# A change to a kernel

A Trainium2 kernel in raw Bass. Each change is traced through the code before it is run; then its result is given, and at the end why.

## The inputs

From the reference program:

~~~python
kernel_name = 'mk_hybrid_d2_jaxref_r8_256fc8'
~~~

The reference program's inputs, by name, type and shape:

~~~text
L0_attn_a_x: float32 [2, 1024, 128]
L0_attn_a_w_in: float32 [384, 128]
L0_attn_a_w_out: float32 [128, 128]
L0_attn_b_norm1_w: float32 [128]
L0_attn_b_norm2_w: float32 [128]
L0_attn_b_g_wq: float32 [128, 128]
L0_attn_b_g_kv_down: float32 [128, 32]
L0_attn_b_g_k_up: float32 [32, 32]
L0_attn_b_g_v_up: float32 [32, 32]
L0_attn_b_g_wo: float32 [128, 128]
L0_attn_b_l_wq: float32 [128, 128]
L0_attn_b_l_wk: float32 [128, 32]
L0_attn_b_l_wv: float32 [128, 32]
L0_attn_b_l_wo: float32 [128, 128]
L0_ffn_w_freq_real: float32 [128, 128]
L0_ffn_w_freq_imag: float32 [128, 128]
L0_ffn_bias: float32 [128]
L1_attn_a_W: float32 [128, 128]
L1_attn_a_b: float32 [128]
L1_attn_b_sf_w: float32 [128, 128]
L1_attn_b_sf_b: float32 [128]
L1_attn_b_mask: float32 [128, 128]
L1_attn_b_wq: float32 [128, 128]
L1_attn_b_bq: float32 [128]
L1_attn_b_wk: float32 [128, 128]
L1_attn_b_bk: float32 [128]
L1_attn_b_wv: float32 [128, 128]
L1_attn_b_bv: float32 [128]
L1_attn_b_wo: float32 [128, 128]
L1_attn_b_bo: float32 [128]
L1_attn_b_ff1_w: float32 [512, 128]
L1_attn_b_ff1_b: float32 [512]
L1_attn_b_ff2_w: float32 [128, 512]
L1_attn_b_ff2_b: float32 [128]
L1_attn_b_g1: float32 [128]
L1_attn_b_b1: float32 [128]
L1_attn_b_g2: float32 [128]
L1_attn_b_b2: float32 [128]
L1_attn_b_g3: float32 [128]
L1_attn_b_b3: float32 [128]
L1_ffn_input_ids: int32 [2, 64]
L1_ffn_gate_w: float32 [16, 128]
L1_ffn_gate_b: float32 [16]
L1_ffn_w13: float32 [16, 128, 128]
L1_ffn_w2: float32 [16, 128, 64]
L1_ffn_w13_s: float32 [128, 128]
L1_ffn_w2_s: float32 [128, 64]
~~~

## The kernel

This version passes the check below. Parts that the changes do not touch are left out, as marked.

~~~python
from contextlib import ExitStack
import numpy as np
import concourse.bass as bass
from concourse import mybir
F32 = mybir.dt.float32
BF16 = mybir.dt.bfloat16
BF16_NP = mybir.dt.np(BF16)
ALU = mybir.AluOpType
ACT = mybir.ActivationFunctionType
AX = mybir.AxisListType
B, S, E = 2, 1024, 128
T = B * S
CH = 512
NC = T // CH
CB = S // CH
P = 128
H, D = 16, E // 16
KVH = 4
G = 4
NG = H // G
KT = S // P
VW = 2 * D
ROWS = 9 * D
PAD = 64
SL = S + PAD
XROWS = 16
WIN_A, WIN_L = 64, 32
HB = P // 2
W_A, W_L = P + WIN_A, HB + WIN_L
NEG = -1e30
SCALE = float(1.0 / np.sqrt(np.float32(D)))
NE, INTER, TOPK = 16, 64, 4
ROUTE = 2.5
NPAIR = NE // 2
FF = 4 * E
NORMS = 13
LANE = 20
AW, AG, AL, AR = 0, 1, 2, 3
GQA = (False, True, True, False)
ROPE = (False, True, True, False)
U_AW, U_F0, U_AG, U_AL, U_F1, U_LOC, U_M0, U_SF, U_AR, U_FF, U_M1 = range(11)
OUT_WEIGHTS = ("a_wo", "g_wo", "l_wo", "r_wo")
DENSE = ("g_wq", "g_wqr", "l_wq", "l_wqr", "r_wq", "r_wk", "l_wk", "l_wkr")
WCOLS = [
    ("a_wq", 128), ("a_wk", 128), ("a_wv", 128), ("a_wo", 128),
    ("g_wq", 128), ("g_wqr", 128), ("g_wo", 128), ("g_kvd", 128), ("g_kup", 32), ("g_kupr", 32), ("g_vup", 32),
    ("l_wq", 128), ("l_wqr", 128), ("l_wk", 32), ("l_wkr", 32), ("l_wv", 32), ("l_wo", 128),
    ("f_re", 128), ("f_im", 128), ("loc_w", 128),
    ("sf_w", 128), ("sf_m", 128), ("r_wq", 128), ("r_wk", 128), ("r_wv", 128), ("r_wo", 128), ("r_bv", 128),
    ("ff1", FF), ("ff2", FF), ("gate_w", NE), ("gate_b", NE),
    ("w_gate", NPAIR * 128 + INTER), ("w_up", NPAIR * 128 + INTER), ("w_down", NPAIR * 128 + 128),
]
VCOLS = ["n1", "n2", "f_b", "loc_b", "sf_b", "r_bq", "r_bk", "r_bo", "ff1_b0", "ff1_b1", "ff1_b2", "ff1_b3",
         "ff2_b", "g1", "b1", "g2", "b2", "g3", "b3"]
CCOLS = [("dft_c", 128), ("dft_s", 128), ("dft_ns", 128), ("idft_c", 128), ("idft_ns", 128), ("ident", 128),
         ("center", 128), ("mean", 128), ("ones", 128), ("head", 128), ("offdiag", 128),
         ("sel_d", 2 * 32), ("per_head", P), ("dense", P), ("part", 2), ("by_head", P), ("keep", P), ("keep_s", P), ("band", W_L), ("group", G),
         ("near", P * (2 * KT - 1))]
BCOLS = [("ident", 128), ("band_q", 2 * W_A), ("band_a", 2 * W_A),
         ("spread", NPAIR * 128)]
def columns(spec):
    at, out = 0, {}
    for name, n in spec:
        out[name] = (at, at + n)
        at += n
    return out, at
WAT, WN = columns(WCOLS)
CAT, CN = columns(CCOLS)
BAT, BN = columns(BCOLS)
VAT = {name: i for i, name in enumerate(VCOLS)}
def build(nc, xt, wp, vp, cp, bp, rope_q, rope_k, bias_q, bias_k, out):
    ctx = ExitStack()
    with ctx:
        def sb(name, shape, dt):
            return ctx.enter_context(nc.sbuf_tensor(name, shape, dt))
        def sem(name):
            return ctx.enter_context(nc.semaphore(name))
        x = sb("x", [P, T], F32)
        hz = sb("hz", [P, G * (S + SL) // 2], F32)
        h, z = hz[:, 0:T], hz[:, T:2 * T]
# ... lines 81 to 84 left out
        eps = sb("eps", [P, 5], F32)
        fm = sb("fm", [P, 128], F32)
        g_kv = sb("g_kv", [P, 2 * P + KVH * D], F32)
        rq = sb("rq", [P, G * (S + SL) // 2], F32)
        rope = rq[:, 0:2 * S].rearrange("p (k s) -> p k s", k=2)
        qd = rq[:, 2 * S:2 * S + T + WIN_L]
        nsq = sb("nsq", [P, NC, CH], F32)
        nrr = sb("nrr", [P, NC, CH], F32)
        vbuf = sb("vbuf", [P, B * KT * H * VW], F32)
        aux = sb("aux", [P, 6 * CH], F32)
        mxq = sb("mxq", [P, B, G * KT], F32)
        mxt = aux[0:G * KT, 0:4 * P].rearrange("p (k i s) -> p k i s", k=2, i=2)
        mxp = aux[0:G * KT, 4 * P:7 * P].bitcast(BF16).rearrange("p (k i s) -> p k i s", k=2, i=3)
        stf = sb("stf", [P, B * G * (S + SL) // 2], F32)
        work = sb("work", [P, 16 * CH], F32)
        stacks = []
        for room in (stf[:, 0:G * (S + SL) // 2], stf[:, G * (S + SL) // 2:], rq[:], hz[:]):
            half = room.bitcast(BF16)
            stacks.append((half[:, 0:G * S].rearrange("p (g s) -> p g s", g=G),
                           half[:, G * S:].rearrange("p (g s) -> p g s", g=G)))
        rb = sb("rb", [P, 2], F32)
        wd = sb("wd", [P, len(DENSE), P], F32)
        prob = work[:].rearrange("p (s g w) -> p s g w", s=2, g=G)
        vd = vbuf[:, 0:B * KT * P].rearrange("p (t e) -> p t e", t=B * KT)
        vq = vbuf[:, B * KT * P:].rearrange("p (t r g c) -> p t r g c", t=B * KT, r=2, g=2)
        vr = vbuf[:, B * KT * P:].rearrange("p (k t h c) -> p k t h c", k=2, t=KT, h=G)
        kz = stf[:, 0:NG * T].rearrange("p (g t) -> p g t", g=NG)
        kn = z
        probs = work[:].rearrange("p (n h s) -> p n h s", n=4, h=G)
        half_out = [t[:].rearrange("p c s -> p (c s)") for t in (nsq, nrr)]
        guess, inverse = aux[:, 0:CH], aux[:, CH:2 * CH]
        nums = aux[:, 2 * CH:2 * CH + T]
        wbf = work[:, 0:12 * CH].bitcast(BF16).rearrange("p (t b i s) -> p t b i s", t=2, b=B, i=3)
        qf = work[:, 12 * CH:14 * CH].rearrange("p (m s) -> p m s", m=2)
        rem = work[:, 14 * CH:16 * CH].rearrange("p (m s) -> p m s", m=2)
        rope_t = work[:, 0:12 * CH].rearrange("p (m k s) -> p m k s", m=4, k=3)
        rcp = work[:, 0:12 * CH].rearrange("p (k c s) -> p k c s", k=3, c=NC)
        xtr = stf[:, 0:T]
        zr = stf[:, T:2 * T].rearrange("p (t d) -> p t d", t=B * KT)
        dacc = stf[:, 2 * T:3 * T]
        dloc = stf[:, 3 * T:4 * T]
        comb = stf[:, 0:T // 2].bitcast(BF16)
        moe = work[:, 0:12 * CH].rearrange("p (k m s) -> p k m s", k=6, m=2)
# ... lines 128 to 131 left out
        ps = ctx.enter_context(nc.psum_tensor("ps", [P, 8, CH], F32))
        def bank(i):
            return ps[:, i, :]
        def two(i):
            return ps[:, i:i + 2, :].rearrange("p a s -> p (a s)")
        def w_(name, rows=P):
            a, b = WAT[name]
            return wsb[0:rows, a:b]
        def d_(name):
            return wd[:, DENSE.index(name), :]
        def by_head(cols):
            return cols.rearrange("p (h g d) -> p h g d", h=G, g=NG)
        def shared_key(cols):
            return cols.rearrange("p (d g) -> p g d", d=D).unsqueeze(1).broadcast_to([P, G, NG, D])
        def c_(name, rows=P):
            a, b = CAT[name]
            return csb[0:rows, a:b]
        def b_(name):
            a, b = BAT[name]
            return bsb[:, a:b]
        def v_(name, rows=P):
            return vsb[0:rows, VAT[name]:VAT[name] + 1]
        def ch(t, c):
            return t[:, c * CH:(c + 1) * CH]
        scr_q = nc.dram_tensor("scr_q", (B, 3, NG, D, G, S), BF16, kind="Internal").ap()
        scr_k = nc.dram_tensor("scr_k", (B, NG, D, 3, G, SL), BF16, kind="Internal").ap()
# ... lines 158 to 255 left out
        GLOBAL_COUNTS = dict(mm=8, t=8, rot=8, sq=8, var=8, ln=8, r=8, q=4, kn=4, kz=10, v=4, vf=4, sc=144, ex=144, mk=40,
                             pv=72, oc=8, sel=2, whole=3, den=2, ld=2, r0=2, u=2, rv=2, each=4, o=4)
        WINDOW_COUNTS = dict(vf=4, vg=8, sc=64, ex=64, pv=16, oc=8, sel=2, whole=3, den=2, ld=2, r0=2, u=2, rv=2,
                             each=4, o=4)
        LOCAL_COUNTS = dict(GLOBAL_COUNTS, sc=32, ex=32, mk=16, pv=16, oe=4, oc=4)
        WAS = {a: {k: sum(n.get(k, 0) for n in (WINDOW_COUNTS, GLOBAL_COUNTS, LOCAL_COUNTS)[0:a]) for k in q}
# ... lines 262 to 265 left out
        w_s = sem("max_scores")
        w_m = sem("max_taken")
# ... lines 268 to 288 left out
        N_OF = {AW: 0, AG: 3, AL: 4, AR: 10}
        TWINS = {2: (3, 1e-6, 3), 8: (9, 1e-5, 4)}
        def second(n, c):
            return 4 * n + 4 * (c // 2) + c % 2 + 1
        def first(n, c):
            return second(n, c) + 2
        def normed(n, c):
            return second(n - 1, c) if n - 1 in TWINS else 4 * n + c + 1
        def centered_up_to(n, c):
            return 4 * (n - (n > 3) - (n > 4) - (n > 9)) + c + 1
        def squared_up_to(n, c):
            return 4 * (n - (n > 3) - (n > 9)) + c + 1
        EARLY = {AW: 3, AG: 3, AL: 2, AR: 3}
        COPIES = {AW: 8, AG: 8, AL: 4, AR: 8}
        def rows_of(a, late):
            return slice(32 * EARLY[a], P) if late else slice(0, 32 * EARLY[a])
        def pair(a, m):
            return 2 * ((m + (2 if a == AG else 0)) % 3)
        def wait_source(eng, n, c):
            s, k = nrm(n)[5]
            eng.wait_ge(s, 16 * NC if k is None else 4 * k + c + 1)
        def outputs(u, c):
            return 4 * (u - (u > U_LOC)) + c + 1
        def spread_bank(c, j):
            return 4 + (c + 1 + (c + j) % 2) % 4
        ROUTE_STEPS = 16
        SETS = [
# ... lines 316 to 320 left out
        NS = len(SETS)
        LAST = (max(i for i, s in enumerate(SETS) for t, q0, _, _ in s if q0 < CH), NS - 1)
        PASSES = [(b, g) for b in range(B) for g in range(NG)]
        def columns_of(g, ones):
            lo = D * (g % 2) + 2 * D * (g // 2 if not ones else 1 - g // 2)
            return slice(lo, lo + D)
        def diagonal(i):
            return [off for t, q0, _, off in SETS[i] if q0 == P * t]
        MASKED = [i for i in range(NS) if diagonal(i)]
        def masked_up_to(n):
            return n // NS * len(MASKED) + sum(i <= n % NS for i in MASKED)
        def diagonal_of(heads, i):
            d = diagonal(i)
            if len(d) == 1:
                return heads[:, :, 0:P].unsqueeze(2)
            return heads.rearrange("p h (k s) -> p h k s", s=P)[:, :, 0::d[1] // P, :]
        def set_of(i):
            return PASSES[i // NS] + (i % NS,)
        MAX_UNITS = 2 * KT
        MAX_AHEAD = 3 * KT
        @block.sync
        def _(sp):
# ... lines 343 to 352 left out
            def rope_load(i):
                sp.dma_start(rope, rope_q[i].rearrange("k p s -> p k s")).then_inc(s_rope, 16)
            def store_parts(b):
                for i in range(3):
                    for t in range(2):
                        done = 2 * (CB * b + CB - 1) + t + 1
                        sp.wait_ge([p_1, p_2, p_3][i], done)
                        if t:
                            to = scr_k[b, :, :, i].rearrange("g d h s -> (g d) h s")[:, :, PAD:SL]
                        else:
                            to = scr_q[b, i].rearrange("g d h s -> (g d h) s")
                        sp.dma_start(to, wbf[:, t, b, i]).then_inc(s_scr[b], 16)
                sp.wait_ge(s_scr[b], 16 * 6)
            def load(k):
# ... lines 367 to 379 left out
                for i in range(3):
                    sp.dma_start(ks[3 * D * i:3 * D * (i + 1)].rearrange("p h s -> p (h s)"), parts).then_inc(done, 16)
                sp.dma_start(ks[ROWS:ROWS + XROWS], bias_k[:, G * g:G * (g + 1), :]).then_inc(done, 16)
            def load_max(k):
                sp.wait_ge(w_n, 4 * (k + 1))
                for i in range(3):
                    r = ROWS + XROWS - 3 + i
                    sp.dma_start(stacks[k % 4][0][r:r + 1].rearrange("p g s -> p (g s)"), mxp[:, k % 2, i, :])\
                      .then_inc(w_l[k % 2], 16)
# ... lines 389 to 403 left out
            zeros = stf[0:B * NG * 3 * D // 2, 0:G * PAD].bitcast(BF16)
            sp.dma_start(scr_k.rearrange("b g d i h s -> (b g d i h) s")[:, 0:PAD], zeros).then_inc(s_pad, 16)
            sp.wait_ge(s_pad, 16)
            window_attention()
# ... lines 408 to 416 left out
        def _(pool):
            def third_parts():
                for m in range(2 * NC):
                    c, t = m // 2, m % 2
                    pool.wait_ge(p_2, m + 1)
                    part = wbf[:, t, c // CB, :, (c % CB) * CH:(c % CB + 1) * CH]
                    nc.gpsimd.tensor_tensor(part[:, 2], rem[:, t], part[:, 1], ALU.subtract).then_inc(p_3, 1)
            def reciprocal():
                for c in range(NC):
                    pool.wait_ge(d_0, c + 1)
                    nc.gpsimd.tensor_tensor(rcp[:, 1, c], ch(dloc, c), rcp[:, 0, c], ALU.mult).then_inc(d_u, 1)
            def set_value_columns(a):
                heads_own = a in (AW, AR)
                nc.gpsimd.memset(vbuf[:, B * KT * P:], 0.0).then_inc(s_vz, 1)
                pool.wait_ge(s_vz, {AW: 1, AG: 4, AR: 7}[a])
                for k in range(2):
                    if heads_own:
                        ins = nc.gpsimd.memset(vr[:, k, :, :, columns_of(k, True)], 1.0)
                    else:
                        for r in range(2):
                            ins = nc.gpsimd.memset(vq[:, :, r, k, columns_of(2 * r + k, True)], 1.0)
                    ins.then_inc(s_vz, 1)
            def normed_heads(a):
                was = WAS[a]
                for m in range(2 * NC):
                    c, rt_ = m // 2, rope_t[:, m % 4]
                    pool.wait_ge(q["r"], was["r"] + m + 1)
                    if m % 2:
                        pool.wait_ge(q["v"], was["v"] + c + 1)
                    nc.gpsimd.tensor_tensor(ch(kn if m % 2 else qd, c), rt_[:, 0], rt_[:, 2], ALU.mult)\
                        .then_inc(q["kn" if m % 2 else "q"], 1)
            def values_of(a, k):
                was, per_pass = WAS[a], 2 if a == AW else NS
                b, g = PASSES[k]
                if k >= 2:
                    pool.wait_ge(q["pv"], was["pv"] + per_pass * (k - 1))
                if k >= 2:
                    nc.gpsimd.memset(vr[:, g % 2, :, :, columns_of(g, True)], 1.0)
                nc.gpsimd.tensor_copy(vr[:, g % 2, :, :, columns_of(g, False)],
                                      vd[:, KT * b:KT * (b + 1), P // NG * g:P // NG * (g + 1)]
                                      .rearrange("p t (h d) -> p t h d", d=D)).then_inc(q["vg"], 1)
            def even_pair_numerators(a, b):
                was = WAS[a]
                pool.wait_ge(q["oc"], was["oc"] + COPIES[a] // 4 * (2 * b + 1))
                nc.gpsimd.tensor_scalar(nums[:, b * S:(b + 1) * S], half_out[0][:, b * S:(b + 1) * S],
                                        c_("part")[:, 0:1], None, ALU.mult).then_inc(q["sel"], 1)
# ... lines 463 to 477 left out
                        nc.gpsimd.tensor_tensor(cells, cells, c_("keep").unsqueeze(1).unsqueeze(1)
                                                .broadcast_to(list(cells.shape)), ALU.mult).then_inc(q["mk"], 1)
# ... lines 480 to 538 left out
        def _(act):
# ... lines 540 to 570 left out
            def parts():
                def part(m, n):
                    c, t = m // 2, m % 2
                    return wbf[:, t, c // CB, n, (c % CB) * CH:(c % CB + 1) * CH]
                for m in range(2 * NC + 1):
                    if m < 2 * NC:
                        act.wait_ge(p_f, m + 1)
                        nc.scalar.activation(part(m, 0), qf[:, m % 2], ACT.Copy).then_inc(p_1, 1)
                    if m:
                        act.wait_ge(p_r1, m)
                        nc.scalar.activation(part(m - 1, 1), rem[:, (m - 1) % 2], ACT.Copy).then_inc(p_2, 1)
            def reciprocal_guess(a, late):
                was, rows = WAS[a], rows_of(a, late)
                act.wait_ge(q["den"], was["den"] + late + 1)
                bias = {"bias": eps[rows, 2:3]} if a == AR else {}
                nc.scalar.activation(guess[rows], bank(late)[rows], ACT.Ln, **bias).then_inc(q["ld"], 1)
                act.wait_ge(q["ld"], was["ld"] + late + 1)
                nc.scalar.activation(guess[rows], guess[rows], ACT.Exp, scale=-1.0).then_inc(q["r0"], 1)
            def window_soft():
                for b in range(B):
                    act.wait_ge(s_scr[b], 16 * 6)
                def copy_half(k, half):
                    b, g = PASSES[k]
                    act.wait_ge(q["pv"], 2 * k + 1 + half)
                    nc.scalar.activation(half_out[g // 2][:, b * S + half * CH:b * S + (half + 1) * CH],
                                         bank(6 + half), ACT.Copy).then_inc(q["oc"], 1)
                for n in range(KT * len(PASSES)):
# ... lines 598 to 602 left out
                    dst = prob[:, st, hd].rearrange("p (a s) -> p a s", a=2)[:, :, 0:2 * W_A]
                    nc.scalar.activation(dst, src, ACT.Exp, scale=SCALE).then_inc(q["ex"], 1)
                    if k and k % 2 == 0 and n % KT == 2:
                        copy_half(k - 1, 0)
# ... lines 607 to 612 left out
            def normed_heads(a):
                was = WAS[a]
                for m in range(2 * NC + 1):
# ... lines 616 to 619 left out
                    if m:
# ... lines 621 to 627 left out
                        act.wait_ge(q["ln"], was["ln"] + m)
                        nc.scalar.activation(rt_[:, 2], rt_[:, 2], ACT.Exp, scale=-0.5).then_inc(q["r"], 1)
                    if m and m % 2 == 0:
                        c = m // 2 - 1
# ... lines 632 to 639 left out
            def global_soft():
# ... lines 641 to 643 left out
                for n in range(NS * len(PASSES)):
                    for k in range(2):
# ... lines 646 to 648 left out
                        nc.scalar.activation(probs[:, n % 4, 2 * k:2 * k + 2].rearrange("p h s -> p (h s)"),
                                             two(2 * ((2 * n + k) % 3)), ACT.Exp, scale=SCALE).then_inc(q["ex"], 1)
                reciprocal_guess(AG, 0)
                b, g = PASSES[-1]
# ... lines 653 to 656 left out
            def local_soft():
# ... lines 658 to 660 left out
                def copy_even(k):
                    b, g = PASSES[k]
                    to = half_out[g // 2][:, b * S:(b + 1) * S].rearrange("p (t s) -> p t s", s=P)
                    act.wait_ge(q["pv"], was["pv"] + 2 * k + 2)
                    nc.scalar.activation(to[:, :, 0:W_L], two(4).rearrange("p (t s) -> p t s", s=P)[:, :, 0:W_L],
                                         ACT.Copy)
                    nc.scalar.activation(to[:, :, W_L:P], two(6).rearrange("p (t s) -> p t s", s=P)[:, :, W_L:P],
                                         ACT.Copy).then_inc(q["oe"], 1)
                for n in range(2 * len(PASSES)):
                    for k in range(2):
# ... lines 671 to 674 left out
                        nc.scalar.activation(probs[:, n % 4, 2 * k:2 * k + 2, 0:w],
                                             ps[:, 2 * k:2 * k + 2, 0:w], ACT.Exp, scale=SCALE).then_inc(q["ex"], 1)
                    if n % 4 == 1 and n > 1:
                        copy_even(n // 2 - 1)
# ... lines 679 to 681 left out
            def relu_heads():
                for c in range(NC):
                    act.wait_ge(q["mm"], WAS[AR]["mm"] + 2 * c + 1)
                    nc.scalar.activation(ch(qd, c), bank(c), ACT.Identity, bias=rb[:, 0:1]).then_inc(q["q"], 1)
                for c in range(NC):
                    act.wait_ge(q["v"], WAS[AR]["v"] + c + 1)
                    act.wait_ge(q["kz"], WAS[AR]["kz"] + c + 1)
                    nc.scalar.activation(ch(kn, c), bank(4 + c), ACT.Identity, bias=rb[:, 1:2])\
                        .then_inc(q["kn"], 1)
            def relu_soft():
                was = WAS[AR]
                def copy_half(k, half):
                    b, g = PASSES[k]
                    act.wait_ge(q["pv"], was["pv"] + NS * k + LAST[half] + 1)
                    nc.scalar.activation(half_out[g // 2][:, b * S + half * CH:b * S + (half + 1) * CH],
                                         bank(6 + half), ACT.Copy).then_inc(q["oc"], 1)
                for n in range(NS * len(PASSES)):
# ... lines 699 to 702 left out
                    nc.scalar.activation(probs[:, n % 4, 0:2].rearrange("p h s -> p (h s)"),
                                         two(2 * ((2 * n) % 3)), ACT.Relu, scale=SCALE).then_inc(q["ex"], 1)
                    if k % 2 and i == NS - 1:
                        copy_half(k, 0)
# ... lines 707 to 711 left out
            def reciprocal():
                for c in range(NC):
                    k, d = c, ch(dloc, c)
                    act.wait_ge(d_add, c + 1)
                    act.wait_ge(l_pv, B * KT)
                    nc.scalar.activation(rcp[:, 2, c], d, ACT.Ln).then_inc(d_ln, 1)
                    act.wait_ge(d_ln, k + 1)
                    nc.scalar.activation(rcp[:, 0, c], rcp[:, 2, c], ACT.Exp, scale=-1.0).then_inc(d_0, 1)
            def moe_layer(i):
                act.wait_ge(m_log, i + 1)
# ... lines 722 to 748 left out
            LOG_EXP = "natural_log_exp_and_others"
# ... lines 750 to 798 left out
        def _(dve):
# ... lines 800 to 805 left out
            def norm(n):
# ... lines 807 to 823 left out
                for c in range(NC):
# ... lines 825 to 831 left out
                    else:
                        nc.vector.scalar_tensor_tensor(out=ch(dst, c), in0=bank(c), scalar=v_(g), in1=nrr[:, c],
                                                       op0=ALU.mult, op1=ALU.mult).then_inc(n_half, 1)
                        dve.wait_ge(n_half, 4 * (n - 9) + c + 1)
                        nc.vector.tensor_scalar(ch(dst, c), ch(dst, c), v_(b), None, ALU.add).then_inc(n_z, 1)
            def residual(u, dst, c, bias=None, src=None):
                dve.wait_ge(s_lin, outputs(u, c))
# ... lines 839 to 850 left out
                dve.wait_ge(s_mid, (4 if u == U_FF else 0) + c + 1)
                nc.vector.tensor_tensor(ch(x, c), ch(x, c), ch(h, c), ALU.add).then_inc(s_res, 1)
            def parts():
                def float_copy(m):
                    c, t = m // 2, m % 2
                    dve.wait_ge(p_mm, m + 1)
                    if m >= 2:
                        dve.wait_ge(p_r1, m - 1)
                    nc.vector.tensor_copy(qf[:, t], bank(c + 4 * t)).then_inc(p_f, 1)
                def rest(m):
                    c, t = m // 2, m % 2
                    dve.wait_ge(p_f, m + 1)
                    dve.wait_ge(p_1, m + 1)
                    if m >= 2:
                        dve.wait_ge(p_2, m - 1)
                        dve.wait_ge(p_3, m - 1)
                    part = wbf[:, t, c // CB, 0, (c % CB) * CH:(c % CB + 1) * CH]
                    nc.vector.tensor_tensor(rem[:, t], qf[:, t], part, ALU.subtract).then_inc(p_r1, 1)
                for m in range(2 * NC + 1):
                    if m < 2 * NC:
# ... lines 871 to 877 left out
                            .then_inc(q["vf"], 1)
            def window_maxima():
                def step(k):
                    n = 4 * k
                    dve.wait_ge(w_t, k + 1)
                    if k >= 2:
                        dve.wait_ge(w_l[k % 2], 48 * (k // 2))
                    top = mxt[:, k % 2, 0]
                    nc.vector.tensor_scalar(top, bank(4)[0:G * KT, 0:P], -1.0, None, ALU.mult).then_inc(w_n, 1)
                    dve.wait_ge(w_n, n + 1)
                    nc.vector.tensor_copy(mxp[:, k % 2, 0], top).then_inc(w_c, 1)
                    dve.wait_ge(w_c, k + 1)
                    nc.vector.tensor_tensor(mxt[:, k % 2, 1], top, mxp[:, k % 2, 0], ALU.subtract).then_inc(w_n, 1)
                    dve.wait_ge(w_n, n + 2)
                    nc.vector.tensor_copy(mxp[:, k % 2, 1], mxt[:, k % 2, 1]).then_inc(w_n, 1)
                    dve.wait_ge(w_n, n + 3)
                    nc.vector.tensor_tensor(mxp[:, k % 2, 2], mxt[:, k % 2, 1], mxp[:, k % 2, 1], ALU.subtract)\
                        .then_inc(w_n, 1)
                for m in range(MAX_UNITS * len(PASSES)):
                    k, u = m // MAX_UNITS, m % MAX_UNITS
                    dve.wait_ge(w_s, m + 1)
                    nc.vector.tensor_reduce(mxq[:, k % 2, 2 * u:2 * u + 2],
                                            bank(4 + m % 2)[:, 0:2 * W_A].rearrange("p (t s) -> p t s", t=2),
                                            AX.X, ALU.max).then_inc(w_m, 1)
                    if u == MAX_UNITS - 1:
                        step(k)
                    if k == len(PASSES) - 1 and u == KT:
                        first_numerators(AW)
            def group_mask(g):
                return c_("group")[:, g:g + 1]
            def normed_heads(a):
                was = WAS[a]
                def first_group_keys(c):
                    dve.wait_ge(q["kn"], was["kn"] + c + 1)
                    nc.vector.tensor_scalar(kz[:, 0, c * CH:(c + 1) * CH], ch(kn, c), group_mask(0), None, ALU.mult)\
                        .then_inc(q["kz"], 1)
                dve.wait_ge(s_rope, 16 * a)
                for m in range(2 * NC + 4):
                    if m < 2 * NC:
                        c, rt_ = m // 2, rope_t[:, m % 4]
                        cols = slice((c % CB) * CH, (c % CB + 1) * CH)
                        dve.wait_ge(q["mm"], was["mm"] + m + 1)
                        if m >= 4:
                            used = "kn" if m % 2 else "q"
                            dve.wait_ge(q[used], was[used] + (m - 4) // 2 + 1)
# ... lines 923 to 925 left out
                        dve.wait_ge(q["t"], was["t"] + m + 1)
                        nc.vector.tensor_tensor(rt_[:, 0], rt_[:, 0], rt_[:, 1], ALU.add).then_inc(q["rot"], 1)
                    if m >= 4 and m % 2:
                        first_group_keys((m - 4) // 2)
            def group_keys(a, b, g):
                was = WAS[a]
                if g == 1 and b == 0:
                    dve.wait_ge(q["kn"], was["kn"] + NC)
                nc.vector.tensor_scalar(kz[:, g, b * S:(b + 1) * S], kn[:, b * S:(b + 1) * S], group_mask(g), None,
                                        ALU.mult).then_inc(q["kz"], 1)
            def global_attention():
                was = WAS[AG]
                def copy_half(k, half):
                    b, g = PASSES[k]
                    dve.wait_ge(q["pv"], was["pv"] + NS * k + LAST[half] + 1)
                    nc.vector.tensor_copy(half_out[g // 2][:, b * S + half * CH:b * S + (half + 1) * CH],
                                          bank(6 + half)).then_inc(q["oc"], 1)
# ... lines 943 to 951 left out
                        nc.vector.tensor_tensor(cells, cells, c_("keep").unsqueeze(1).unsqueeze(1)
                                                .broadcast_to(list(cells.shape)), ALU.mult).then_inc(q["mk"], 1)
# ... lines 954 to 957 left out
            def local_attention():
                was = WAS[AL]
                band = c_("band").unsqueeze(1).unsqueeze(1).broadcast_to([P, G, 4, W_L])
                def add_odd(k):
                    b, g = PASSES[k]
                    to = half_out[g // 2][:, b * S + HB:(b + 1) * S].rearrange("p (t s) -> p t s", s=HB)
                    dve.wait_ge(q["oe"], was["oe"] + k // 2 + 1)
                    nc.vector.tensor_tensor(to[:, :, 0:W_L - HB],
                                            two(6)[:, HB:S].rearrange("p (t s) -> p t s", s=HB)[:, :, 0:W_L - HB],
                                            to[:, :, 0:W_L - HB], ALU.add).then_inc(q["oc"], 1)
                for g in range(1, NG):
                    group_keys(AL, 0, g)
                for n in range(2 * len(PASSES)):
                    dve.wait_ge(q["ex"], was["ex"] + 2 * n + 2)
                    cells = probs[:, n % 4, :, 0:4 * W_L].rearrange("p h (t s) -> p h t s", t=4)
                    nc.vector.tensor_tensor(cells, cells, band, ALU.mult).then_inc(q["mk"], 1)
                    if n % 4 == 1 and n > 1:
                        add_odd(n // 2 - 1)
# ... lines 976 to 980 left out
            def relu_heads():
                was = WAS[AR]
                for c in range(NC):
                    dve.wait_ge(q["mm"], was["mm"] + 2 * c + 2)
                    nc.vector.tensor_scalar(kz[:, 0, c * CH:(c + 1) * CH], bank(4 + c), rb[:, 1:2], group_mask(0),
                                            ALU.add, ALU.mult).then_inc(q["kz"], 1)
                bv = w_("r_bv")
                for c in range(NC):
                    dve.wait_ge(q["v"], was["v"] + c + 1)
                    nc.vector.tensor_tensor(vd[:, 4 * c:4 * c + 4], bank(c).rearrange("p (t e) -> p t e", t=4),
                                            bv.unsqueeze(1).broadcast_to([P, 4, P]), ALU.add).then_inc(q["vf"], 1)
            def relu_attention():
                was = WAS[AR]
# ... lines 994 to 1016 left out
            def odd_pair_numerators(a, cols):
                nc.vector.scalar_tensor_tensor(out=nums[:, cols], in0=half_out[1][:, cols], scalar=c_("part")[:, 1:2],
                                               in1=nums[:, cols], op0=ALU.mult, op1=ALU.add).then_inc(q["whole"], 1)
            def first_numerators(a):
                was = WAS[a]
                dve.wait_ge(q["sel"], was["sel"] + 1)
                dve.wait_ge(q["oc"], was["oc"] + COPIES[a] // 2)
                odd_pair_numerators(a, slice(0, S))
            def late_numerators(a, c):
                was = WAS[a]
                dve.wait_ge(q["sel"], was["sel"] + 2)
                dve.wait_ge(q["oc"], was["oc"] + (COPIES[a] if a == AL else COPIES[a] - NC + c + 1))
                odd_pair_numerators(a, slice(c * CH, (c + 1) * CH))
            def attention_end(a, u, dst, bias=None):
                was = WAS[a]
                def reciprocal_of(late):
                    rows = rows_of(a, late)
                    dve.wait_ge(q["r0"], was["r0"] + late + 1)
                    if a == AR:
                        ins = nc.vector.scalar_tensor_tensor(out=inverse[rows], in0=bank(late)[rows], scalar=1e-9,
                                                             in1=guess[rows], op0=ALU.add, op1=ALU.mult)
                    else:
                        ins = nc.vector.tensor_tensor(inverse[rows], bank(late)[rows], guess[rows], ALU.mult)
                    ins.then_inc(q["u"], 1)
                    dve.wait_ge(q["u"], was["u"] + late + 1)
                    nc.vector.scalar_tensor_tensor(out=inverse[rows], in0=inverse[rows], scalar=-2.0, in1=guess[rows],
                                                   op0=ALU.add, op1=ALU.mult).then_inc(q["rv"], 1)
                def divide(c):
                    dve.wait_ge(q["each"], was["each"] + c + 1)
                    dve.wait_ge(q["whole"], was["whole"] + max(c, 1))
                    nc.vector.tensor_tensor(ch(nums, c), bank((2, 3, 0, 1)[c]), ch(nums, c), ALU.mult).then_inc(q["o"], 1)
                reciprocal_of(0)
# ... lines 1049 to 1075 left out
                def done(ins):
                    step[0] += 1
                    ins.then_inc(m_d, 1)
                def after():
                    dve.wait_ge(m_d, step[0])
# ... lines 1081 to 1183 left out
            for v in range(B * KT + 1):
# ... lines 1185 to 1192 left out
                if v:
# ... lines 1194 to 1200 left out
                    else:
                        dve.wait_ge(l_acc, u)
                        nc.vector.tensor_tensor(acc, acc, wt, ALU.add).then_inc(l_acc, 1)
            for c in range(NC):
                dve.wait_ge(l_den, c + 1)
                nc.vector.tensor_scalar(ch(dloc, c), bank(c), 1e-7, None, ALU.add).then_inc(d_add, 1)
            for c in range(NC):
                k = c
                dve.wait_ge(d_u, k + 1)
                nc.vector.scalar_tensor_tensor(out=rcp[:, 2, c], in0=rcp[:, 1, c], scalar=-2.0,
                                               in1=rcp[:, 0, c], op0=ALU.add, op1=ALU.mult).then_inc(d_v, 1)
                dve.wait_ge(d_v, k + 1)
                dve.wait_ge(l_pv, B * KT)
                nc.vector.scalar_tensor_tensor(out=rcp[:, 2, c], in0=bank(4 + c), scalar=-1.0,
                                               in1=rcp[:, 2, c], op0=ALU.mult, op1=ALU.mult).then_inc(d_o, 1)
                dve.wait_ge(d_o, k + 1)
                nc.vector.tensor_tensor(ch(x, c), ch(x, c), rcp[:, 2, c], ALU.add).then_inc(s_res, 1)
            norm(7)
            moe_layer(0)
# ... lines 1220 to 1232 left out
        def _(pe):
            def mm(o, l, r, start=True, stop=True):
                return nc.tensor.matmul(o, l, r, start=start, stop=stop, skip_group_check=True)
            def norm(n):
                src, _, kind, _, _, _ = nrm(n)
                if kind == "ln":
                    for c in range(NC):
                        wait_source(pe, n, c)
                        mm(bank(c), c_("center"), ch(src, c)).then_inc(n_cen, 1)
                for c in range(NC):
                    pe.wait_ge(n_sq, squared_up_to(n, c))
                    mm(bank(4 + c), c_("mean"), nsq[:, c]).then_inc(n_var, 1)
            def window_heads():
                for c in range(NC + 1):
                    if c < NC:
                        pe.wait_ge(n_z, c + 1)
                        mm(bank(c), w_("a_wq"), ch(z, c)).then_inc(p_mm, 1)
                        mm(bank(c + 4), w_("a_wk"), ch(z, c)).then_inc(p_mm, 1)
                    if c:
                        pe.wait_ge(p_f, 2 * c - 1)
                        values_by_token(c - 1, bank(c - 1), w_("a_wv")).then_inc(p_v, 1)
            def values_by_token(c, o, wv):
                r = wv.shape[1]
                for tt in range(4):
                    ins = mm(o[:, tt * r:(tt + 1) * r], z[:, (4 * c + tt) * P:(4 * c + tt + 1) * P], wv)
                return ins
            def window_attention():
                rows = ROWS + XROWS
                pe.wait_ge(p_f, 2 * NC)
                pe.wait_ge(q["vf"], NC)
                def max_unit(m):
                    k, u = m // MAX_UNITS, m % MAX_UNITS
                    if u == 0:
                        pe.wait_ge(w_st[k % 4], 128 * (k // 4 + 1))
                        if k:
                            pe.wait_ge(w_n, 4 * (k - 1) + 1)
                    if m >= 2:
                        pe.wait_ge(w_m, m - 1)
                    qs, ks = stacks[k % 4]
                    o, hd = bank(4 + m % 2), u // 4
                    mm(o[:, 0:2 * W_A], b_("ident"), b_("band_q"), True, False)
                    for j in range(2):
                        t = 2 * (u % 4) + j
                        ins = mm(o[:, j * W_A:(j + 1) * W_A], qs[0:rows, hd, t * P:(t + 1) * P],
                                 ks[0:rows, hd, t * P:t * P + W_A], False, j == 1)
                    ins.then_inc(w_s, 1)
                def transposed_maxima(k):
                    pe.wait_ge(w_m, MAX_UNITS * (k + 1))
                    nc.tensor.transpose(bank(4)[0:G * KT, 0:P], mxq[:, k % 2, :], c_("ident")).then_inc(w_t, 1)
                def score_unit(n):
                    k, st, hd = n // KT, n % KT // G, n % G
                    if n % KT == 0:
                        pe.wait_ge(w_l[k % 2], 48 * (k // 2 + 1))
                    if n >= 2:
                        pe.wait_ge(q["ex"], n - 1)
                    qs, ks = stacks[k % 4]
                    for half in range(2):
                        o = bank(2 * (n % 2) + half)
                        mm(o[:, 0:2 * W_A], b_("ident"), b_("band_a"), True, False)
                        for j in range(2):
                            t = 4 * st + 2 * half + j
                            wt = min(W_A, S - t * P)
                            ins = mm(o[:, j * W_A:j * W_A + wt], ks[0:rows, hd, PAD + t * P:PAD + (t + 1) * P],
                                     qs[0:rows, hd, t * P:t * P + wt], False, j == 1)
                    ins.then_inc(q["sc"], 1)
                def values(k, st):
# ... lines 1299 to 1337 left out
            def normed_heads(a):
# ... lines 1339 to 1346 left out
                for m in range(2 * NC + 1):
# ... lines 1348 to 1368 left out
                    if m:
                        pe.wait_ge(q["sq"], was["sq"] + m)
                        mm(bank(pair(a, m - 1)), c_("head"), rope_t[:, (m - 1) % 4, 1]).then_inc(q["var"], 1)
            def relu_heads():
                was, n = WAS[AR], N_OF[AR]
                for c in range(NC + 1):
                    if c < NC:
                        pe.wait_ge(n_z, 4 * n + c + 1)
                        mm(bank(c), d_("r_wq"), ch(z, c)).then_inc(q["mm"], 1)
                        mm(bank(4 + c), d_("r_wk"), ch(z, c)).then_inc(q["mm"], 1)
                    if c:
                        pe.wait_ge(q["q"], was["q"] + c)
                        values_by_token(c - 1, bank(c - 1), w_("r_wv")).then_inc(q["v"], 1)
            def keys_of(k):
                b, g = PASSES[k]
                return NC if k == 0 else NC + (g if b == 0 else 3 + g if g else 0)
# ... lines 1385 to 1489 left out
            def denominators(a, late):
                was, o = WAS[a], bank(late)
                if late:
                    pe.wait_ge(q["oc"], was["oc"] + COPIES[a])
                else:
                    pe.wait_ge(q["oc"], was["oc"] + (2 if a == AL else 7))
                for k in range(2):
                    for c in range(EARLY[a], NC) if late else range(EARLY[a]):
                        ins = mm(o[32 * c:32 * c + 32], c_("sel_d")[:, 32 * k:32 * k + 32], ch(half_out[k], c),
                                 k == 0, k == 1)
                ins.then_inc(q["den"], 1)
            def attention_end(a, wo):
                was = WAS[a]
                def on_rows(c):
                    pe.wait_ge(q["rv"], was["rv"] + (c >= EARLY[a]) + 1)
                    mm(bank((2, 3, 0, 1)[c]), c_("per_head")[32 * c:32 * c + 32], inverse[32 * c:32 * c + 32])\
                        .then_inc(q["each"], 1)
                def project(c):
                    pe.wait_ge(q["o"], was["o"] + c + 1)
                    mm(bank(4 + c), w_(wo), ch(nums, c)).then_inc(s_lin, 1)
# ... lines 1510 to 1518 left out
            def linear(u, n, lhs):
                for c in range(NC):
                    pe.wait_ge(n_z, normed(n, c))
                    if n - 1 in TWINS:
                        pe.wait_ge(n_ln, first(n - 1, c))
                    mm(bank(4 + c), lhs, ch(z, c)).then_inc(s_lin, 1)
            def moe_layer(i, n):
# ... lines 1526 to 1544 left out
                def gate_up(c, j):
                    k = (i * NC + c) * NPAIR + j
                    if k >= 2:
                        pe.wait_ge(m_su, k - 1)
                    mm(bank(k % 2), w_("w_gate")[:, j * P:(j + 1) * P], ch(z, c))
                    mm(bank(2 + k % 2), w_("w_up")[:, j * P:(j + 1) * P], ch(z, c))
                def spread(c, j):
                    k = (i * NC + c) * NPAIR + j
                    if k - 1 > i * NC * NPAIR:
                        pe.wait_ge(m_h, k - 1)
                    mm(bank(spread_bank(c, j)), b_("spread")[:, j * P:(j + 1) * P], ch(comb, c)).then_inc(m_gu, 1)
                def down(c, j):
                    k = (i * NC + c) * NPAIR + j
                    pe.wait_ge(m_h, k + 1)
                    return mm(bank(4 + c), w_("w_down")[:, j * P:(j + 1) * P], moe[:, 2, k % 2], j == 0, j == NPAIR - 1)
# ... lines 1560 to 1583 left out
            mm(ps[:, 0, 0:128], w_("f_re"), c_("dft_c"), True, False)
            mm(ps[:, 0, 0:128], w_("f_im"), c_("dft_s"), False, True).then_inc(s_fa, 1)
            mm(ps[:, 1, 0:128], w_("f_im"), c_("dft_c"), True, False)
            mm(ps[:, 1, 0:128], w_("f_re"), c_("dft_ns"), False, True).then_inc(s_fa, 1)
            pe.wait_ge(s_fb, 2)
            mm(ps[:, 2, 0:128], nsq[:, 0, 0:128], c_("idft_c"), True, False)
            mm(ps[:, 2, 0:128], nsq[:, 1, 0:128], c_("idft_ns"), False, True).then_inc(s_fa, 1)
            a0 = WAT["g_kup"][0]
            mm(ps[:, 3, 0:96], w_("g_kvd", 32), wsb[0:32, a0:a0 + 96]).then_inc(s_fa, 1)
            mm(ps[:, 4, 0:2], c_("by_head"), vsb[:, VAT["r_bq"]:VAT["r_bq"] + 2]).then_inc(s_fa, 1)
            for k, name in enumerate(OUT_WEIGHTS):
                ins = mm(ps[:, 5, k * P:(k + 1) * P], c_("dense"), w_(name))
# ... lines 1596 to 1639 left out
            for c in range(NC):
                if c == 0:
                    pe.wait_ge(l_acc, B * KT)
                    pe.wait_ge(l_w, B * KT)
                mm(bank(c), c_("ones"), ch(dacc, c)).then_inc(l_den, 1)
            norm(7)
            moe_layer(0, 7)
# ... lines 1647 to 1667 left out
def bf16_parts(v):
    out, rest = [], v.astype(np.float32)
    for _ in range(3):
        part = rest.astype(BF16_NP)
        out.append(part)
        rest = rest - part.astype(np.float32)
    return out
def float_constants():
    c = np.zeros((P, CN), np.float32)
    def put(name, v):
        a, b = CAT[name]
        c[0:v.shape[0], a:b] = v
# ... lines 1680 to 1683 left out
    put("dft_ns", -np.sin(ang))
    put("idft_c", np.cos(ang) / P)
    put("idft_ns", -np.sin(ang) / P)
    put("ident", np.eye(P))
    put("center", np.eye(P) - 1.0 / P)
    put("mean", np.full((P, P), 1.0 / P))
    put("ones", np.ones((P, P)))
    put("by_head", i[:, None] == (i % (D * G) % D * G + i // (D * G) + i % (D * G) // D * D * G)[None, :])
    put("head", (i[:, None] // D == i[None, :] // D) / D)
    den, each, dense = np.zeros((2, P, 32)), np.zeros((P, P)), np.zeros((P, P))
    for hd in range(G):
        for g in range(NG):
            k, gg, j = g // 2, g % 2, NG * hd + g
            den[k, 32 * hd + 2 * D * (1 - k) + D * gg, [j, j + 16]] = 1.0
            rows = 32 * hd + D * g + np.arange(D)
            for lane in range(NC):
                each[32 * lane + j, rows] = -1.0
            dense[(g * G + hd) * D + np.arange(D), rows] = 1.0
    put("sel_d", np.concatenate(list(den), axis=1))
    put("per_head", each)
    put("dense", dense)
    put("part", np.stack([i % 32 < 16, i % 32 >= 16], axis=1))
    keep = (i[None, :] >= i[:, None]).astype(np.float32)
    put("keep", keep)
    put("keep_s", keep * np.float32(SCALE))
    ahead = np.arange(W_L)[None, :] - i[:, None] % HB
    put("band", (ahead >= 0) & (ahead < WIN_L))
    put("group", i[:, None] // D % NG == np.arange(NG)[None, :])
    put("offdiag", 1.0 - np.eye(P))
    dist = np.abs(np.arange(P * (2 * KT - 1))[None, :] - P * (KT - 1) - i[:, None]).astype(np.float32)
    near = np.float32(1.0) / (dist + np.float32(1e-7)) * (dist != 0).astype(np.float32)
    put("near", near)
    return c
def bfloat_constants():
    c = np.zeros((P, BN), np.float32)
    def put(name, v):
        a, b = BAT[name]
        c[0:v.shape[0], a:b] = v
    i = np.arange(P)[:, None]
    put("ident", np.eye(P))
    w = np.arange(W_A)[None, :]
    ok = (i - w + PAD >= 0) & (i - w + PAD <= WIN_A)
    put("band_q", np.tile(np.where(ok, 0.0, NEG), (1, 2)))
    ok = (w - i >= 0) & (w - i <= WIN_A)
    put("band_a", np.tile(np.where(ok, 0.0, NEG), (1, 2)))
    spread = np.zeros((P, NPAIR, 2, INTER), np.float32)
    for e in range(NE):
        for part in range(3):
            spread[32 * part + e, e // 2, e % 2, :] = 1.0
    put("spread", spread.reshape(P, -1))
    return c.astype(BF16_NP)
def rope_tables():
    q = np.zeros((2, 2, P, S), np.float32)
    for n, base in enumerate((1000000.0, 10000.0)):
        inv = np.float32(1.0) / np.float32(base) ** (np.arange(0, D, 2, dtype=np.float32) / np.float32(D))
        f = np.arange(S, dtype=np.float32)[:, None] * inv.astype(np.float32)[None, :]
        cos, sin = np.cos(f).astype(np.float32), np.sin(f).astype(np.float32)
        for row in range(P):
            d = row % D
            q[n, 0, row] = cos[:, d // 2]
            q[n, 1, row] = (-1.0 if d % 2 == 0 else 1.0) * sin[:, d // 2]
    return q, q[:, :, 0:1, 0:1].copy()
def window_bias():
    slope = np.exp2(-(np.arange(H, dtype=np.float32) + 1.0) * 8.0 / H).astype(np.float32)
# ... lines 1748 to 1762 left out
def kernel(**inputs):
# ... lines 1764 to 1771 left out
    def put(name, a):
        lo, hi = WAT[name]
        w[0:a.shape[0], lo:hi] = a
# ... lines 1775 to 1829 left out
    args = [nc.dram_tensor(n, a.shape, mybir.dt.from_np(a.dtype), kind="ExternalInput").ap()
            for n, a in arrays.items()]
    args.append(nc.dram_tensor("out_x", (E, T), F32, kind="ExternalOutput").ap())
# ... lines 1833 to 1836 left out
~~~

## The check

Each version is built for the chip and then run in the instruction-level simulator with its race detector on. The run must end, and the outputs must be finite and agree with the reference within bounds. A version can fail by a data race, a semaphore race, a deadlock, NaN or inf, wrong values, a read of memory that it has not written, or a refusal by the build. The simulator fills memory that was never written with NaN and refuses most reads of bytes that still belong to an earlier tile. The race detector takes semaphore waits and drains, with what follows from them, as order. Queue order serves between TensorE's matmuls and transposes, except in the row-tile case below; on another engine it does not order a compute instruction's write after an earlier compute instruction's read, whatever the distance. It also counts as data races, when nothing orders them, two engines on one PSUM bank and 32-partition quadrant, reads included; two matmuls from different row tiles of one tiling mode into one bank and quadrant; and two Pool instructions in which different Q7 cores both read or both write the same 16 partitions, the cores being counted from each operand's start partition. A wait on an engine's compute instruction covers its earlier compute instructions. Most reads of SBUF or PSUM bytes last written under another tensor's name are refused, padding included.

## Change 1, to the kernel above

~~~diff
--- before.py
+++ after.py
@@ -54,9 +54,9 @@
          "ff2_b", "g1", "b1", "g2", "b2", "g3", "b3"]
 CCOLS = [("dft_c", 128), ("dft_s", 128), ("dft_ns", 128), ("idft_c", 128), ("idft_ns", 128), ("ident", 128),
          ("center", 128), ("mean", 128), ("ones", 128), ("head", 128), ("offdiag", 128),
-         ("sel_d", 2 * 32), ("per_head", P), ("dense", P), ("part", 2), ("by_head", P), ("keep", P), ("keep_s", P), ("band", W_L), ("group", G),
+         ("sel_d", 2 * 32), ("per_head", P), ("dense", P), ("part", 2), ("band_q", W_A), ("by_head", P), ("keep", P), ("keep_s", P), ("band", W_L), ("group", G),
          ("near", P * (2 * KT - 1))]
-BCOLS = [("ident", 128), ("band_q", 2 * W_A), ("band_a", 2 * W_A),
+BCOLS = [("ident", 128), ("band_a", 2 * W_A),
          ("spread", NPAIR * 128)]
 def columns(spec):
     at, out = 0, {}
@@ -103,6 +103,7 @@
             stacks.append((half[:, 0:G * S].rearrange("p (g s) -> p g s", g=G),
                            half[:, G * S:].rearrange("p (g s) -> p g s", g=G)))
         rb = sb("rb", [P, 2], F32)
+        masked = sb("masked", [P, 4, W_A], BF16)
         wd = sb("wd", [P, len(DENSE), P], F32)
         prob = work[:].rearrange("p (s g w) -> p s g w", s=2, g=G)
         vd = vbuf[:, 0:B * KT * P].rearrange("p (t e) -> p t e", t=B * KT)
@@ -896,9 +897,13 @@
                 for m in range(MAX_UNITS * len(PASSES)):
                     k, u = m // MAX_UNITS, m % MAX_UNITS
                     dve.wait_ge(w_s, m + 1)
-                    nc.vector.tensor_reduce(mxq[:, k % 2, 2 * u:2 * u + 2],
-                                            bank(4 + m % 2)[:, 0:2 * W_A].rearrange("p (t s) -> p t s", t=2),
-                                            AX.X, ALU.max).then_inc(w_m, 1)
+                    if m >= 2:
+                        dve.wait_ge(w_m, m - 1)
+                    for j in range(2):
+                        ins = nc.vector.tensor_tensor_reduce(
+                            out=masked[:, 2 * (m % 2) + j], in0=bank(4 + m % 2)[:, j * W_A:(j + 1) * W_A], in1=c_("band_q"), scale=1.0,
+                            scalar=NEG, op0=ALU.add, op1=ALU.max, accum_out=mxq[:, k % 2, 2 * u + j:2 * u + j + 1])
+                    ins.then_inc(w_m, 1)
                     if u == MAX_UNITS - 1:
                         step(k)
                     if k == len(PASSES) - 1 and u == KT:
@@ -1270,11 +1275,10 @@
                         pe.wait_ge(w_m, m - 1)
                     qs, ks = stacks[k % 4]
                     o, hd = bank(4 + m % 2), u // 4
-                    mm(o[:, 0:2 * W_A], b_("ident"), b_("band_q"), True, False)
                     for j in range(2):
                         t = 2 * (u % 4) + j
                         ins = mm(o[:, j * W_A:(j + 1) * W_A], qs[0:rows, hd, t * P:(t + 1) * P],
-                                 ks[0:rows, hd, t * P:t * P + W_A], False, j == 1)
+                                 ks[0:rows, hd, t * P:t * P + W_A])
                     ins.then_inc(w_s, 1)
                 def transposed_maxima(k):
                     pe.wait_ge(w_m, MAX_UNITS * (k + 1))
@@ -1702,6 +1706,8 @@
     put("sel_d", np.concatenate(list(den), axis=1))
     put("per_head", each)
     put("dense", dense)
+    w = np.arange(W_A)[None, :] - i[:, None] - PAD
+    put("band_q", np.where((w <= 0) & (w >= -WIN_A), 0.0, NEG))
     put("part", np.stack([i % 32 < 16, i % 32 >= 16], axis=1))
     keep = (i[None, :] >= i[:, None]).astype(np.float32)
     put("keep", keep)
@@ -1722,8 +1728,6 @@
     i = np.arange(P)[:, None]
     put("ident", np.eye(P))
     w = np.arange(W_A)[None, :]
-    ok = (i - w + PAD >= 0) & (i - w + PAD <= WIN_A)
-    put("band_q", np.tile(np.where(ok, 0.0, NEG), (1, 2)))
     ok = (w - i >= 0) & (w - i <= WIN_A)
     put("band_a", np.tile(np.where(ok, 0.0, NEG), (1, 2)))
     spread = np.zeros((P, NPAIR, 2, INTER), np.float32)
~~~

### Trace

1. The diff, hunk by hunk.
- `CCOLS` gains `("band_q", W_A)` after `"part"`, and `BCOLS` loses its 2 * W_A `band_q`.
- A new SBUF tensor `masked`, [P, 4, W_A] BF16, is added.
- In `window_maxima` one `tensor_reduce` becomes a self-wait on `w_m` and two `tensor_tensor_reduce`, reading banks 4/5 and `c_("band_q")`, and writing `masked` and `mxq`.
- In `max_unit` the identity matmul is removed, and the two score matmuls become single groups with default start and stop.
- `float_constants` puts `band_q`, and `bfloat_constants` drops it.

2. Constants: is the mask the same? W_A = 128 + 64 = 192. The old condition was `(i - w + PAD >= 0) & (i - w + PAD <= WIN_A)`. The new `w` is w - i - 64, with `(w <= 0) & (w >= -WIN_A)`. That is i - w + 64 between 0 and 64, so it is identical. For row i = 0, columns 0 to 64 are open. For row 127, columns 127 to 191 are open. The old product of the identity with the mask gave row i its own mask row, and it used the same 192 columns for both tiles. The name `i` in `float_constants` is indexed as `i[:, None]`, so the new array is [128, 192] and matches its slot. No later printed line of that function uses `w` otherwise.

3. Column offsets. `c_`, `b_` and both `put` functions go through `CAT` and `BAT`, so inserting or removing a name shifts every user together. The only printed `b_("band_q")` is the removed one. `b_("band_a")` now starts at 128, and `put("band_a", ...)` still tiles two copies to 384 columns. The helper `w = np.arange(W_A)[None, :]` remains above it in `bfloat_constants`.

4. Space in bytes per partition. x 8192, hz 16896, eps 20, fm 512, g_kv 1152, rq 16896, nsq and nrr 16384, vbuf 16384, aux 12288, mxq 256, stf 33792, work 32768, rb 8, wd 4096 come to 159644. `wsb` has 7264 columns, 29056 if fp32. The old `csb` has 4134 columns, 16536. The old `bsb` has 1920 bf16 columns, 3840. `vsb` is 76. The old total is 209152.
The change adds 768 for `csb`, takes 768 from `bsb`, and adds 4 * 192 * 2 = 1536 for `masked`, giving 210688. The Trainium skill's SBUF page gives about 208 KiB usable, so about 2,100 bytes remain, less a little padding. Lines 81 to 84 and 128 to 131 are left out. The first group must hold the four constant tensors counted here. An extra buffer in the second would narrow the margin, so a small doubt stays.

5. TensorE, accumulation. The earlier group opened with the identity matmul, start True, and the two score matmuls added to it. Now j = 0 writes columns 0:192 and j = 1 writes 192:384, both with `start=True, stop=True` from `mm`. Does the second start destroy the first result? The Trainium skill's PSUM page states that `first_mm` clears the written bits of the bank and not its data. Nothing accumulates onto columns 0:192 after that, so they survive. 384 fp32 columns fit in a 512-column bank. Both matmuls have rows = 72 + 16 = 88 from partition 0, so they use the same row placement.

6. TensorE operands. The largest t is 7, so `ks[..., 896:1088]` ends exactly at SL = 1088. The same bytes were read before. The waits ahead of the removed instruction (`w_st`, `w_n`, `w_m`) stand above the loop and now guard the first score matmul.

7. PSUM reuse across the two DVE reads. For m = 0, PE writes bank 4 and increments `w_s` to 1. DVE waits for `w_s` 1, reads columns 0:192, then 192:384, and only the second increments `w_m` to 1. For m = 2, PE waits `w_m` >= 1, so both reads of bank 4 are finished: the wait covers the earlier instruction of the same engine. For m = 9, PE waits for 8, which means units 0 to 7, and the last user of bank 5 was m = 7. At m = 127 the wait is 126, which covers m = 125. While DVE reads one bank, PE may write only the other.

8. Transposition. `transposed_maxima(k)` waits `w_m` >= 16 * (k + 1). After unit 15 the count is exactly 16, because there is still one increment per unit. Both columns of all 16 units are then in `mxq[:, k % 2, :]`, 32 columns. The wait also covers bank 4, last read at m = 14. The next pass starts after `w_n` >= 4 * (k - 1) + 1, so the DVE read of the transposed values is ordered too.

9. Rewriting `mxq`. Pass 2 rewrites slot 0, which the transpose of pass 0 read. `step(0)` waits `w_t` >= 1 on DVE before the units of passes 1 and 2. Within one pass the writes of `2 * u + j` fill 0 to 31 once each, so there two accumulator outputs never share an element.

10. Can `masked` race with itself? Unit 0 writes slots 0 and 1, unit 1 writes slots 2 and 3, and unit 2 returns to 0 and 1. The line `dve.wait_ge(w_m, m - 1)` at m = 2 waits for 1, the end of unit 0, and the j = 0 write of unit 0 is covered as earlier work. At m = 127 the wait is 126, which covers unit 125, the earlier owner of slots 2 and 3. Nothing reads `masked`. The self-wait is on already issued work, so it cannot deadlock, and DVE is the only printed incrementer.

11. Operand legality of the new op. `in0` is PSUM fp32 [128, 192], `in1` is SBUF fp32 [128, 192], and `out` is SBUF bf16 [128, 192]. The Trainium skill's PSUM page allows VectorE one PSUM tensor input, and there is exactly one. All operands start at partition 0, so the pair of SBUF inputs starting in different quadrants does not arise. `accum_out` is fp32 [128, 1]. Does bf16 `out` spoil the maximum? VectorE computes in fp32, and the maximum goes to the fp32 accumulator. Even a rounded maximum would be one common shift of a row's exponentials, which the division by their sum cancels. -1e30 lies within bf16 range.

12. Values. With scale 1.0 the element is score + mask, and the reduction is max from NEG. Every row has 65 open columns, so the seed never wins. Masked cells become -1e30 as before. `step(k)` receives the same maxima in the same order 2u + j.

13. First read of `c_("band_q")`. The load of `csb` and DVE's early waits are in left-out lines, so that order is not shown directly. The maxima start after `w_s`, which follows the window heads, scratch stores and stack loads. Those depend on norms whose PE work reads `c_("center")` and `c_("mean")` of the same tensor, long after the start. No printed line suggests a late load of this column range.

14. Weighing. No certain fault appears. The riskiest new access is the double write of `masked` and `mxq` with one increment per pair. It is closed by `dve.wait_ge(w_m, m - 1)` and by `ins.then_inc(w_m, 1)` sitting on the second op. Remaining doubts are the margin of about 2,100 bytes and the builder's treatment of the accumulator form. The forecast is a pass.

Verdict before the run: it passes the check (chance of passing: 82 in 100).

### Result

The version passed the check. It also gave the right result on a Trainium2 chip.

## Why change 1 passed

A near version failed with a data race:

~~~text
RaceCondition: Single-core race (core 0)
WRITE(masked) without proper synchronization with prior op WRITE(masked) which is DVE instruction #43, but this WRITE is only synchronized with DVE instructions through #42.
Prior Instruction I-2417 : DVE TENSOR_TENSOR_REDUCE_ADD_MAX wait:S[max_scores]>=1 out=[dt.bfloat16@masked_set:[[384, 128], [1, 192]], dt.float32@mxq_set:[[64, 128], [1, 1]]] in=[dt.float32@ps_set+2048:[[4096, 128], [1, 192]], dt.float32@csb_set+1730:[[4326, 128], [1, 192]], -1000000000000000000000000000000, 1] isa_opcode=174 verify=True op_name=TENSOR_TENSOR_REDUCE_ADD_MAX rd1_en=True subdim=0 shape=CustomDveShape.TTSS imm2=0.0 row=1 perf_max=0 stateful=False 
[cut]
~~~

From that version to this one:

~~~diff
--- before.py
+++ after.py
@@ -104,5 +104,5 @@
                            half[:, G * S:].rearrange("p (g s) -> p g s", g=G)))
         rb = sb("rb", [P, 2], F32)
-        masked = sb("masked", [P, 2, W_A], BF16)
+        masked = sb("masked", [P, 4, W_A], BF16)
         wd = sb("wd", [P, len(DENSE), P], F32)
         prob = work[:].rearrange("p (s g w) -> p s g w", s=2, g=G)
@@ -898,7 +898,9 @@
                     k, u = m // MAX_UNITS, m % MAX_UNITS
                     dve.wait_ge(w_s, m + 1)
+                    if m >= 2:
+                        dve.wait_ge(w_m, m - 1)
                     for j in range(2):
                         ins = nc.vector.tensor_tensor_reduce(
-                            out=masked[:, j], in0=bank(4 + m % 2)[:, j * W_A:(j + 1) * W_A], in1=c_("band_q"), scale=1.0,
+                            out=masked[:, 2 * (m % 2) + j], in0=bank(4 + m % 2)[:, j * W_A:(j + 1) * W_A], in1=c_("band_q"), scale=1.0,
                             scalar=NEG, op0=ALU.add, op1=ALU.max, accum_out=mxq[:, k % 2, 2 * u + j:2 * u + j + 1])
                     ins.then_inc(w_m, 1)
~~~

The place most likely to break is `masked`, a dump that no printed line reads but that every `tensor_tensor_reduce` writes. One Vector write must be ordered with an earlier write of the same bytes, and the message shows that queue order did not serve.

In the near version `out=masked[:, j]` had two slots. The prior write in the message is to `masked_set` at offset 0, with `S[max_scores]>=1` and `mxq_set` at offset 0, so it is unit 0, j = 0. The later write is likely unit 1, j = 0. Unit 1 waits only `w_s` >= 2, and `max_unit` waits on `w_m` only from `if m >= 2`, so nothing covered instruction #43.

Now `masked[:, 2 * (m % 2) + j]` sends unit 1 to slots 2 and 3, and reuse begins at unit 2. There `dve.wait_ge(w_m, m - 1)` waits for 1, raised by the second reduction of unit 0; by the check's rule it covers the first as well. At m = 127 it waits for 126, covering unit 125.

The four slots are the essential part. From unit 2 on, `w_s` >= m + 1 already follows from the PE wait `w_m` >= m - 1, so the added wait repeats an order that the chain gives. Four slots without that wait: not run.

The trace in hindsight. Step 10 decided it: unit 1 gets its own slots, and each reuse waits for the unit two back. Its order holds, though it credits the explicit wait alone; `dve.wait_ge(w_s, m + 1)`, through the PE wait on `w_m`, gives the same order from unit 2. The sums recount: 209152 + 768 - 768 + 1536 = 210688, with about 2,100 left below about 212,800.

The pass settles the space doubt of step 4, which rested partly on left-out lines, and the builder's acceptance of the accumulator form in step 11. It also shows that `band_q` was loaded before its first read; step 13 only inferred that, since the load and early waits are left out. The message confirms the placement: `csb_set` has row 4326 = 4134 + 192, and `band_q` starts at column 1730.

To carry over. When a fused Vector reduction adds a throwaway output, check its writes against each other as carefully as the real result: count its slots, and find the wait that covers the previous owner of each slot at its first reuse.
